# Graph attention layer with layer norms, residuals and a GELU feed-forward

A Trainium2 kernel in raw Bass, and a series of changes to it. Each change is traced through the code, then its result is given.

The kernel first normalises `x` in groups of 512 rows, projects it to `wh` and to the two attention terms in `sd`, and starts to split the scaled node values into three bf16 parts in `vals`, which is completed during the first row group. A narrow pass then goes over row groups and units of four column blocks. The gpsimd engine loads adjacency chunks into a ring of four `masks`, the tensor engine transposes them into `flipped`, the scalar and vector engines make `pos` and `neg`, and the tensor engine accumulates both sides in `acc`, while `finish_rows` completes the previous group. If the range of the destination scores exceeds `WIDE`, a dense pass recomputes every row with a max-subtracted softmax in buffers borrowed from the narrow pass. Hand-placed semaphores order all engines, and waits also order dependent instructions on the vector engine itself.

## The inputs

The reference program's inputs, by name, type and shape:

~~~text
x: float32 [8192, 256]
adj: int32 [8192, 8192]
L0_gnn_W: float32 [256, 32]
L0_gnn_a: float32 [64, 1]
L0_gnn_fc_w: float32 [256, 32]
L0_gnn_fc_b: float32 [256]
L0_gnn_ln1_g: float32 [256]
L0_gnn_ln1_b: float32 [256]
L0_gnn_ln2_g: float32 [256]
L0_gnn_ln2_b: float32 [256]
L0_gnn_fc1_w: float32 [512, 256]
L0_gnn_fc1_b: float32 [512]
L0_gnn_fc2_w: float32 [256, 512]
L0_gnn_fc2_b: float32 [256]
~~~

## The kernel

This version passes the check below.

~~~python
from contextlib import ExitStack
import concourse.bass as bass
from concourse import mybir
F32 = mybir.dt.float32
BF16 = mybir.dt.bfloat16
ALU = mybir.AluOpType
ACT = mybir.ActivationFunctionType
AX_X = mybir.AxisListType.X
RMAX = bass.bass_isa.ReduceOp.max
P = 128
ALPHA = 0.2
EPS = 1e-5
PARTS = 3
WIDE = 60.0
TINY = 1e-30
MASKED = -9e15
STEEP = 2.0 ** 40
def build_gat(nc, x, adj, w, w_t, a_pair, fc_t, fc_b, ln1_gb, ln2_gb, fc1_t, fc1_b, fc2_t, fc2_b, out):
    N, DIM = x.shape
    F = w.shape[1]
    FO = F + 1
    HID = fc1_t.shape[1]
    KC = DIM // P
    HC = HID // P
    JB = N // P
    ROWS = 512
    RB = ROWS // P
    GROUPS = N // ROWS
    UNIT = 4
    UNITS = JB // UNIT
    CHUNKS = UNITS // 2
    CCOLS = N // CHUNKS
    X_RING = 4
    RING = 4
    AHEAD = RING - 1
    W3 = PARTS * FO
    CONSTS = 6
    CONSTS_ALL = CONSTS + PARTS + 2
    NODE_STEPS = 6
    ATT_STEPS = 8
    BAT = 16
    x_v = x.rearrange("(n p) d -> p n d", p=P)
    adj_v = adj.rearrange("(n p) j -> p n j", p=P)
    out_v = out.rearrange("(n p) d -> p n d", p=P)
    with ExitStack() as ctx:
        def sb(name, shape, dt=F32):
            return ctx.enter_context(nc.sbuf_tensor(name, shape, dt))
        def pb(name, shape, dt=F32):
            return ctx.enter_context(nc.psum_tensor(name, shape, dt))
        def sem(name):
            return ctx.enter_context(nc.semaphore(name))
        w_aug = sb("w_aug", [P, KC, F + 2])
        w_tr = sb("w_tr", [F, DIM])
        a_sd = sb("a_sd", [F, 2])
        fc_sb = sb("fc_sb", [F, DIM])
        fcb_row = sb("fcb_row", [P, DIM])
        fc2b_row = sb("fc2b_row", [P, DIM])
        ln1 = sb("ln1", [P, 2, KC])
        ln2 = sb("ln2", [P, 2, KC])
        fc1_sb = sb("fc1_sb", [P, KC, HID])
        fc1b = sb("fc1b", [P, HC])
        fc2_sb = sb("fc2_sb", [P, HC, DIM])
        ident = sb("ident", [P, P])
        identb = sb("identb", [P, P], BF16)
        ones_n = sb("ones_n", [P, P])
        fold3 = sb("fold3", [W3, FO])
        minus_half = sb("minus_half", [P, RB])
        eps = sb("eps", [P, RB])
        scratch = sb("scratch", [P, 1])
        f_dst_range = sb("f_dst_range", [P, 1])
        wide = sb("wide", [P, 1])
        wh = sb("wh", [P, JB, FO])
        sd = sb("sd", [P, 2, JB])
        s_rows = sb("s_rows", [P, N])
        s_now = sb("s_now", [P, ROWS])
        s_turned = sb("s_turned", [JB, P])
        steep_d = sb("steep_d", [P, JB])
        edge = sb("edge", [P, 2])
        edge_all = sb("edge_all", [P, 2])
        d_shift = sb("d_shift", [P, JB])
        s_top = sb("s_top", [P, JB])
        s_guard = sb("s_guard", [P, JB])
        row_args = sb("row_args", [P, 2, JB])
        row_scale = sb("row_scale", [P, 2, JB])
        col_scale = sb("col_scale", [P, 2, JB])
        wh_sum = sb("wh_sum", [P, F])
        mean_row = sb("mean_row", [P, F])
        vals = [sb(f"vals{k}", [P, JB, W3], BF16) for k in range(2)]
        cut = [sb(f"cut{k}", [P, BAT, FO]) for k in range(2)]
        masks = [sb(f"masks{k}", [P, RB, CCOLS], BF16) for k in range(RING)]
        above = [sb(f"above{k}", [P, UNIT, ROWS], BF16) for k in range(2)]
        pos = [sb(f"pos{k}", [P, UNIT, ROWS], BF16) for k in range(2)]
        neg = [sb(f"neg{k}", [P, UNIT, ROWS], BF16) for k in range(2)]
        sums = sb("sums", [W3, 2, ROWS])
        scaled = [sb(f"scaled{k}", [P, RB, FO]) for k in range(2)]
        total = sb("total", [P, RB, FO])
        lonely = sb("lonely", [P, RB])
        lonely_mean = sb("lonely_mean", [P, RB, F])
        denom = sb("denom", [P, RB])
        inv_denom = sb("inv_denom", [P, RB])
        numer = sb("numer", [P, RB, F])
        att = sb("att", [P, RB, F])
        att_t = sb("att_t", [F, ROWS])
        x_in = [sb(f"x_in{k}", [P, RB, DIM]) for k in range(2)]
        x_fcb = x_in[1]
        x_mid = sb("x_mid", [P, RB, DIM])
        x_fc2b = sb("x_fc2b", [P, RB, DIM])
        h_n = sb("h_n", [P, RB, DIM])
        h_t = sb("h_t", [P, KC, ROWS])
        act_t = sb("act_t", [P, HC, ROWS])
        y_out = sb("y_out", [P, RB, DIM])
        stats = [sb(f"stats{k}", [P, RB, 6]) for k in range(2)]
        mean_var = [sb(f"mean_var{k}", [P, RB, 2]) for k in range(2)]
        var_eps = sb("var_eps", [P, RB])
        rstd = [sb(f"rstd{k}", [P, RB]) for k in range(2)]
        flipped = [pb(f"flipped{k}", [P, UNIT, ROWS], BF16) for k in range(2)]
        acc = [pb(f"acc{k}", [P, ROWS]) for k in range(2)]
        tail = [pb(f"tail{k}", [P, ROWS]) for k in range(2)]
        pre_x = [x_in[0], x_in[1], x_mid, x_fc2b]
        pre_h = [h_n[:], y_out[:]]
        pre_t = [h_t[:], act_t[:, 0:KC, :]]
        spare = flipped[0][:].rearrange("p j r -> p (j r)").bitcast(F32)
        pre_tail = [[tail[c][:] for c in range(KC)], [spare[:, c * ROWS:(c + 1) * ROWS] for c in range(KC)]]
        DENSE_COLS = 2 * ROWS
        DENSE_STEPS = N // DENSE_COLS
        HALF = N // 2
        dense_adj = [masks[k][:].rearrange("p r c -> p (r c)") for k in range(2)]
        scores = pos[0][:].rearrange("p j r -> p (j r)").bitcast(F32)
        ceiling = neg[0][:].rearrange("p j r -> p (j r)").bitcast(F32)
        weights_t = above[0][:].rearrange("p j r -> p (j r)").bitcast(F32)
        d_rows = s_rows
        dense_s = sb("dense_s", [P, 1])
        dense_tops = sb("dense_tops", [P, DENSE_STEPS])
        dense_top = sb("dense_top", [P, 1])
        s_dram = nc.dram_tensor("s_dram", [1, N], F32).ap()
        w_landed = sem("w_landed")
        gb_landed = sem("gb_landed")
        tail_w_landed = sem("tail_w_landed")
        x_landed = [sem(f"x_landed{k}") for k in range(X_RING)]
        consts = sem("consts")
        wa_ready = sem("wa_ready")
        wa_saved = sem("wa_saved")
        stat_step = sem("stat_step")
        stats_done = sem("stats_done")
        rstd_step = sem("rstd_step")
        rstd_done = sem("rstd_done")
        normed = sem("normed")
        h_flipped = sem("h_flipped")
        h_t_done = sem("h_t_done")
        projected = sem("projected")
        nodes_saved = sem("nodes_saved")
        s_flipped = sem("s_flipped")
        s_turned_ready = sem("s_turned_ready")
        s_written = sem("s_written")
        s_landed = [sem("s_landed_first"), sem("s_landed_rest")]
        node_step = sem("node_step")
        edges_local = sem("edges_local")
        edges_done = sem("edges_done")
        scales_ready = sem("scales_ready")
        wh_summed = sem("wh_summed")
        mean_ready = sem("mean_ready")
        mean_saved = sem("mean_saved")
        cut_step = sem("cut_step")
        vals_ready = sem("vals_ready")
        adj_landed = [sem(f"adj_landed{k}") for k in range(RING)]
        mask_ready = sem("mask_ready")
        chunk_flipped = sem("chunk_flipped")
        unit_flipped = sem("unit_flipped")
        rows_taken = sem("rows_taken")
        above_ready = sem("above_ready")
        pos_ready = sem("pos_ready")
        neg_ready = sem("neg_ready")
        unit_added = sem("unit_added")
        sums_saved = sem("sums_saved")
        folded = sem("folded")
        att_step = sem("att_step")
        att_flipped = sem("att_flipped")
        att_t_ready = sem("att_t_ready")
        proj_ready = sem("proj_ready")
        x_fcb_ready = sem("x_fcb_ready")
        x_mid_ready = sem("x_mid_ready")
        stats2_step = sem("stats2_step")
        stats2_done = sem("stats2_done")
        rstd2_step = sem("rstd2_step")
        rstd2_done = sem("rstd2_done")
        x_fc2b_ready = sem("x_fc2b_ready")
        normed2 = sem("normed2")
        h2_flipped = sem("h2_flipped")
        h2_t_done = sem("h2_t_done")
        fc1_ready = sem("fc1_ready")
        gelu_done = sem("gelu_done")
        fc2_ready = sem("fc2_ready")
        y_ready = sem("y_ready")
        y_stored = sem("y_stored")
        x2_landed = sem("x2_landed")
        wide_ready = sem("wide_ready")
        d_flipped = sem("d_flipped")
        d_turned_ready = sem("d_turned_ready")
        d_written = sem("d_written")
        d_landed = sem("d_landed")
        dense_landed = sem("dense_landed")
        dense_step = sem("dense_step")
        dense_scores = sem("dense_scores")
        dense_exps = sem("dense_exps")
        dense_flipped = sem("dense_flipped")
        dense_copied = sem("dense_copied")
        dense_added = sem("dense_added")
        def over_groups(eng, body):
            body(0, first=True)
            with eng.Fori(1, GROUPS - 1) as g:
                body(g)
            body(GROUPS - 1, last=True)
        def over_turns(eng, body):
            body(0, first=True)
            with eng.Fori(1, GROUPS // X_RING - 1) as i:
                body(i)
            body(GROUPS // X_RING - 1, last=True)
        def if_wide(eng):
            eng.wait_ge(wide_ready, 1)
            return eng.If(eng.value_load(wide[0:1, 0:1].bitcast(mybir.dt.int32)) != 0)
        block = ctx.enter_context(nc.Block())
        @block.sync
        def _(sp):
            def load_x(to, n):
                return sp.dma_start(to[:], x_v[:, bass.ds(n * RB, RB), :])
            load_x(pre_x[0], 0).then_inc(x_landed[0], 16)
            sp.dma_start(w_tr[:], w_t).then_inc(w_landed, 16)
            sp.dma_start(a_sd[:], a_pair).then_inc(w_landed, 16)
            sp.dma_start(ln1[:], ln1_gb).then_inc(gb_landed, 16)
            sp.dma_start(w_aug[:, :, 0:F], w.rearrange("(c p) f -> p c f", p=P)).then_inc(w_landed, 16)
            for k in range(1, X_RING):
                load_x(pre_x[k], k).then_inc(x_landed[k], 16)
            sp.dma_start(ln2[:], ln2_gb).then_inc(tail_w_landed, 16)
            sp.dma_start(fc1b[:], fc1_b).then_inc(tail_w_landed, 16)
            sp.dma_start(fc_sb[:], fc_t).then_inc(tail_w_landed, 16)
            sp.dma_start(fc1_sb[:], fc1_t.rearrange("(c p) h -> p c h", p=P)).then_inc(tail_w_landed, 16)
            sp.dma_start(fc2_sb[:], fc2_t.rearrange("(c p) d -> p c d", p=P)).then_inc(tail_w_landed, 16)
            sp.dma_start(fcb_row[:], fc_b.to_broadcast([P, DIM])).then_inc(tail_w_landed, 16)
            sp.dma_start(fc2b_row[:], fc2_b.to_broadcast([P, DIM])).then_inc(tail_w_landed, 16)
            with sp.Fori(1, GROUPS // X_RING) as i:
                for k in range(X_RING):
                    sp.wait_ge(normed, (i - 1) * X_RING + k + 1)
                    load_x(pre_x[k], i * X_RING + k).then_inc(x_landed[k], 16)
            def store(q, part, at):
                half = RB // 2
                sp.wait_ge(y_ready, q * 2 + part + 1)
                sp.dma_start(out_v[:, bass.ds(at * RB + part * half, half), :],
                             y_out[:, part * half:(part + 1) * half, :]).then_inc(y_stored, 16)
            def finish(q, at, first=False):
                if not first:
                    sp.wait_ge(x_fcb_ready, q)
                    sp.wait_ge(y_stored, q * 2 * 16)
                load_x(x_in[0], at).then_inc(x2_landed, 16)
                store(q, 0, at)
                store(q, 1, at)
            sp.wait_ge(s_turned_ready, 1)
            sp.dma_start(s_dram.rearrange("a (b p) -> (a b) p", p=P), s_turned[:]).then_inc(s_written, 16)
            sp.wait_ge(s_written, 16)
            for k, at in enumerate((slice(0, ROWS), slice(ROWS, N))):
                sp.dma_start(s_rows[:, at], s_dram[:, at].to_broadcast([P, at.stop - at.start]))\
                    .then_inc(s_landed[k], 16)
            finish(0, 0, first=True)
            with sp.Fori(1, GROUPS) as q:
                finish(q, q)
            sp.wait_ge(y_stored, 16 * 2 * GROUPS)
            with if_wide(sp):
                sp.wait_ge(d_turned_ready, 1)
                sp.dma_start(s_dram.rearrange("a (b p) -> (a b) p", p=P), s_turned[:]).then_inc(d_written, 16)
                sp.wait_ge(d_written, 16)
                sp.wait_ge(rows_taken, GROUPS)
                sp.dma_start(d_rows[:], s_dram.to_broadcast([P, N])).then_inc(d_landed, 16)
                with sp.Fori(0, GROUPS) as g:
                    finish(GROUPS + g, g)
                sp.wait_ge(y_stored, 16 * 4 * GROUPS)
        @block.gpsimd
        def _(pool):
            def load_chunk(g, c):
                pool.dma_start(masks[c % RING][:], adj_v[:, bass.ds(g * RB, RB), c * CCOLS:(c + 1) * CCOLS])\
                    .then_inc(adj_landed[c % RING], 16)
            nc.gpsimd.memset(ident[:], 0.0).then_inc(consts, 1)
            nc.gpsimd.memset(fold3[:], 0.0).then_inc(consts, 1)
            nc.gpsimd.memset(minus_half[:], -0.5).then_inc(consts, 1)
            nc.gpsimd.memset(eps[:], EPS).then_inc(consts, 1)
            nc.gpsimd.memset(wh[:, :, F:FO], 1.0).then_inc(consts, 1)
            nc.gpsimd.memset(ones_n[:], 1.0 / N).then_inc(consts, 1)
            pool.wait_ge(consts, CONSTS)
            nc.gpsimd.affine_select(out=ident[:], in_=ident[:], compare_op=ALU.not_equal, fill=1.0,
                                    base=0, pattern=[[-1, P]], channel_multiplier=1).then_inc(consts, 1)
            for part in range(PARTS):
                nc.gpsimd.affine_select(out=fold3[:], in_=fold3[:], compare_op=ALU.not_equal, fill=1.0,
                                        base=-part * FO, pattern=[[-1, FO]], channel_multiplier=1)\
                    .then_inc(consts, 1)
                pool.wait_ge(consts, CONSTS + 2 + part)
            nc.gpsimd.tensor_copy(identb[:], ident[:]).then_inc(consts, 1)
            for c in range(AHEAD):
                load_chunk(0, c)
            def inverse_deviation(step, base, mv, to, done):
                nc.gpsimd.tensor_tensor(var_eps[:], mv[:, :, 1], eps[:], ALU.add).then_inc(step, 1)
                pool.wait_ge(step, base + 1)
                nc.gpsimd.tensor_tensor(to[:], var_eps[:], minus_half[:], ALU.pow).then_inc(done, 1)
                pool.wait_ge(done, base + 1)
            with pool.Fori(0, GROUPS // X_RING) as i:
                for k in range(X_RING):
                    t = i * X_RING + k
                    pool.wait_ge(stats_done, t + 1)
                    inverse_deviation(rstd_step, t, mean_var[k % 2], rstd[k % 2], rstd_done)
            pool.wait_ge(edges_local, 2)
            nc.gpsimd.partition_all_reduce(edge_all[:], edge[:], P, RMAX).then_inc(edges_done, 1)
            pool.wait_ge(tail_w_landed, 7 * 16)
            def body(g, first=False, last=False):
                q = g - 1
                for c in range(CHUNKS):
                    if not (last and c + AHEAD >= CHUNKS):
                        if not (first and c == 0):
                            pool.wait_ge(chunk_flipped, g * CHUNKS + c)
                        ahead = c + AHEAD
                        load_chunk(g + ahead // CHUNKS, ahead % CHUNKS)
                    if not first:
                        finish_rows(q, c)
            def finish_rows(q, c):
                if c == 0:
                    pool.wait_ge(x2_landed, 16 * (q + 1))
                    nc.gpsimd.tensor_tensor(x_fcb[:], x_in[0][:],
                                            fcb_row[:].unsqueeze(1).to_broadcast([P, RB, DIM]),
                                            ALU.add).then_inc(x_fcb_ready, 1)
                if c == 2:
                    pool.wait_ge(stats2_done, q + 1)
                    inverse_deviation(rstd2_step, q, mean_var[0], rstd[0], rstd2_done)
                    pool.wait_ge(x_mid_ready, q + 1)
                    nc.gpsimd.tensor_tensor(x_fc2b[:], x_mid[:],
                                            fc2b_row[:].unsqueeze(1).to_broadcast([P, RB, DIM]),
                                            ALU.add).then_inc(x_fc2b_ready, 1)
            over_groups(pool, body)
            for c in range(CHUNKS):
                finish_rows(GROUPS - 1, c)
            with if_wide(pool):
                pool.wait_ge(chunk_flipped, GROUPS * CHUNKS)
                with pool.Fori(0, GROUPS) as g:
                    with pool.Fori(0, RB) as r:
                        n = g * RB + r
                        pool.wait_ge(att_step, GROUPS * ATT_STEPS + n * (ATT_STEPS // RB))
                        for k in range(2):
                            pool.dma_start(dense_adj[k], adj_v[:, n, k * HALF:(k + 1) * HALF])\
                                .then_inc(dense_landed, 16)
                    for c in range(CHUNKS):
                        finish_rows(GROUPS + g, c)
        def affine_flip(to, got, gb, ready):
            for c in range(KC):
                last = nc.scalar.activation(to[:, c, :], got[c], ACT.Identity,
                                            bias=gb[:, 1, c:c + 1], scale=gb[:, 0, c:c + 1])
            last.then_inc(ready, 1)
        @block.scalar
        def _(act):
            act.wait_ge(wa_ready, 1)
            for c in range(KC):
                last = nc.scalar.activation(w_aug[:, c, F:F + 2], acc[1][:, 2 * c:2 * c + 2], ACT.Copy)
            last.then_inc(wa_saved, 1)
            def save_nodes(t, k):
                got = acc[k][:, 0:RB * (F + 2)].rearrange("p (r f) -> p r f", r=RB)
                nc.scalar.activation(wh[:, bass.ds(t * RB, RB), 0:F], got[:, :, 0:F], ACT.Copy)
                nc.scalar.activation(sd[:, :, bass.ds(t * RB, RB)],
                                     got[:, :, F:F + 2].rearrange("p r k -> p k r"), ACT.Copy)\
                    .then_inc(nodes_saved, 1)
            act.wait_ge(consts, CONSTS_ALL)
            act.wait_ge(gb_landed, 16)
            def turn(i, first=False, last=False):
                for k in range(X_RING):
                    t = i * X_RING + k
                    if not (first and k == 0):
                        act.wait_ge(projected, t)
                    act.wait_ge(h_flipped, t + 1)
                    affine_flip(pre_t[k % 2], pre_tail[k % 2], ln1, h_t_done)
                    if not (first and k == 0):
                        save_nodes(t - 1, (k - 1) % 2)
            over_turns(act, turn)
            act.wait_ge(projected, GROUPS)
            save_nodes(GROUPS - 1, 1)
            act.wait_ge(s_flipped, 1)
            nc.scalar.activation(s_turned[:], tail[1][0:JB, 0:P], ACT.Copy).then_inc(s_turned_ready, 1)
            act.wait_ge(node_step, NODE_STEPS)
            nc.scalar.activation(col_scale[:, 0, :], d_shift[:], ACT.Exp)
            nc.scalar.activation(col_scale[:, 1, :], d_shift[:], ACT.Exp, scale=ALPHA)
            nc.scalar.activation(row_scale[:], row_args[:], ACT.Exp).then_inc(scales_ready, 1)
            nc.scalar.preload_act_table(ACT.Gelu)
            def mark(g, u):
                for j in range(UNIT):
                    jb = u * UNIT + j
                    last = nc.scalar.activation(above[u % 2][:, j, :], s_now[:],
                                                ACT.Relu, bias=steep_d[:, jb:jb + 1])
                last.then_inc(above_ready, 1)
            def finish_rows(q, u):
                if u == 0:
                    act.wait_ge(unit_added, (q + 1) * UNITS)
                    for k in range(2):
                        last = nc.scalar.activation(sums[:, k, :], acc[k][0:W3, :], ACT.Copy)
                    last.then_inc(sums_saved, 1)
                if u == 3:
                    act.wait_ge(att_flipped, q + 1)
                    nc.scalar.activation(att_t[:], tail[1][0:F, :], ACT.Copy).then_inc(att_t_ready, 1)
                if u == 7:
                    act.wait_ge(h2_flipped, q + 1)
                    affine_flip(h_t, [t[:] for t in tail], ln2, h2_t_done)
                if 8 <= u < 8 + HC:
                    m = u - 8
                    act.wait_ge(fc1_ready, q * HC + m + 1)
                    nc.scalar.activation(act_t[:, m, :], tail[m % 2][:], ACT.Gelu,
                                         bias=fc1b[:, m:m + 1]).then_inc(gelu_done, 1)
            def body(g, first=False, last=False):
                for u in range(UNITS):
                    if not (last and u == UNITS - 1):
                        if u == UNITS - 1:
                            act.wait_ge(rows_taken, g + 2)
                        if not (first and u == 0):
                            act.wait_ge(pos_ready, g * UNITS + u)
                        nxt = u + 1
                        mark(g + nxt // UNITS, nxt % UNITS)
                    if not first:
                        finish_rows(g - 1, u)
            act.wait_ge(tail_w_landed, 7 * 16)
            act.wait_ge(rows_taken, 1)
            mark(0, 0)
            over_groups(act, body)
            for u in range(UNITS):
                finish_rows(GROUPS - 1, u)
            with if_wide(act):
                act.wait_ge(s_written, 16)
                act.wait_ge(d_flipped, 1)
                nc.scalar.activation(s_turned[:], tail[1][0:JB, 0:P], ACT.Copy).then_inc(d_turned_ready, 1)
                with act.Fori(0, GROUPS) as g:
                    with act.Fori(0, RB) as r:
                        with act.Fori(0, DENSE_STEPS) as c:
                            K = (g * RB + r) * DENSE_STEPS + c
                            act.wait_ge(dense_scores, K + 1)
                            nc.scalar.activation(scores, scores, ACT.Exp, bias=dense_top[:])\
                                .then_inc(dense_exps, 1)
                            act.wait_ge(dense_flipped, K + 1)
                            for k in range(2):
                                last = nc.scalar.activation(weights_t[:, k * ROWS:(k + 1) * ROWS],
                                                            tail[k][:], ACT.Copy)
                            last.then_inc(dense_copied, 1)
                    for u in range(1, UNITS):
                        finish_rows(GROUPS + g, u)
        @block.tensor
        def _(pe):
            pe.wait_ge(w_landed, 3 * 16)
            for c in range(KC):
                last = nc.tensor.matmul(acc[1][:, 2 * c:2 * c + 2], w_tr[:, c * P:(c + 1) * P], a_sd[:],
                                        start=True, stop=True)
            last.then_inc(wa_ready, 1)
            pe.wait_ge(consts, CONSTS_ALL)
            pe.wait_ge(wa_saved, 1)
            def flip_rows(rows, to, done):
                for c in range(KC):
                    for r in range(RB):
                        last = nc.tensor.transpose(to[c][:, r * P:(r + 1) * P],
                                                   rows[:, r, c * P:(c + 1) * P], ident[:])
                last.then_inc(done, 1)
            def flip_group(t, k, free=None):
                pe.wait_ge(normed, t + 1)
                if free is not None:
                    pe.wait_ge(h_t_done, free)
                flip_rows(pre_h[k], pre_tail[k], h_flipped)
            def project(t, k, free=None):
                pe.wait_ge(h_t_done, t + 1)
                if free is not None:
                    pe.wait_ge(nodes_saved, free)
                for r in range(RB):
                    for c in range(KC):
                        last = nc.tensor.matmul(acc[k][:, r * (F + 2):(r + 1) * (F + 2)],
                                                pre_t[k][:, c, r * P:(r + 1) * P], w_aug[:, c, :],
                                                start=(c == 0), stop=(c == KC - 1))
                last.then_inc(projected, 1)
            def turn(i, first=False, last=False):
                for k in range(X_RING):
                    t = i * X_RING + k
                    if not (last and k == X_RING - 1):
                        flip_group(t + 1, (k + 1) % 2, None if first and k == 0 else t)
                    project(t, k % 2, None if first and k < 2 else t - 1)
            flip_group(0, 0)
            over_turns(pe, turn)
            pe.wait_ge(nodes_saved, GROUPS)
            nc.tensor.transpose(tail[1][0:JB, 0:P], sd[:, 0, :], ident[:]).then_inc(s_flipped, 1)
            pe.wait_ge(wh_summed, 1)
            nc.tensor.matmul(tail[0][:, 0:F], ones_n[:], wh_sum[:], start=True, stop=True).then_inc(mean_ready, 1)
            pe.wait_ge(mean_saved, 1)
            def flip(g, u):
                c = u // 2
                if u % 2 == 0:
                    pe.wait_ge(mask_ready, g * CHUNKS + c + 1)
                for j in range(UNIT):
                    col = (u % 2 * UNIT + j) * P
                    for r in range(RB):
                        last = nc.tensor.transpose(flipped[u % 2][:, j, r * P:(r + 1) * P],
                                                   masks[c % RING][:, r, col:col + P], identb[:])
                last.then_inc(unit_flipped, 1)
                if u % 2:
                    pe.wait_ge(unit_flipped, g * UNITS + u + 1)
                    pe.sem_inc(chunk_flipped, 1)
            def add(g, u):
                for k, side, ready in ((0, pos, pos_ready), (1, neg, neg_ready)):
                    pe.wait_ge(ready, g * UNITS + u + 1)
                    for j in range(UNIT):
                        jb = u * UNIT + j
                        last = nc.tensor.matmul(acc[k][0:W3, :], vals[k][:, jb, :], side[u % 2][:, j, :],
                                                start=(jb == 0), stop=(jb == JB - 1))
                last.then_inc(unit_added, 1)
            def finish_rows(q, u):
                if u == 1:
                    pe.wait_ge(sums_saved, q + 1)
                    for r in range(RB):
                        for k in range(2):
                            last = nc.tensor.matmul(tail[0][:, (2 * r + k) * FO:(2 * r + k + 1) * FO],
                                                    sums[:, k, r * P:(r + 1) * P], fold3[:],
                                                    start=True, stop=True)
                    last.then_inc(folded, 1)
                if u == 3:
                    pe.wait_ge(att_step, (q + 1) * ATT_STEPS)
                    for r in range(RB):
                        last = nc.tensor.transpose(tail[1][0:F, r * P:(r + 1) * P], att[:, r, :], ident[:])
                    last.then_inc(att_flipped, 1)
                if u == 4:
                    pe.wait_ge(att_t_ready, q + 1)
                    for r in range(RB):
                        last = nc.tensor.matmul(tail[r // 2][:, r % 2 * DIM:(r % 2 + 1) * DIM],
                                                att_t[:, r * P:(r + 1) * P], fc_sb[:], start=True, stop=True)
                    last.then_inc(proj_ready, 1)
                if u == 7:
                    pe.wait_ge(normed2, q + 1)
                    flip_rows(h_n, tail, h2_flipped)
                if 8 <= u < 8 + HC:
                    m = u - 8
                    pe.wait_ge(h2_t_done, q + 1)
                    if m >= 2:
                        pe.wait_ge(gelu_done, q * HC + m - 1)
                    for c in range(KC):
                        last = nc.tensor.matmul(tail[m % 2][:], fc1_sb[:, c, m * P:(m + 1) * P], h_t[:, c, :],
                                                start=(c == 0), stop=(c == KC - 1))
                    last.then_inc(fc1_ready, 1)
                if 12 <= u < 15:
                    pe.wait_ge(gelu_done, (q + 1) * HC)
                    for r in ((0,), (1,), (2, 3))[u - 12]:
                        for m in range(HC):
                            last = nc.tensor.matmul(tail[r // 2][:, r % 2 * DIM:(r % 2 + 1) * DIM],
                                                    act_t[:, m, r * P:(r + 1) * P], fc2_sb[:, m, :],
                                                    start=(m == 0), stop=(m == HC - 1))
                    if u > 12:
                        last.then_inc(fc2_ready, 1)
            def body(g, first=False, last=False):
                for u in range(UNITS):
                    if not (first and u < 2):
                        pe.wait_ge(neg_ready, g * UNITS + u - 1)
                    flip(g, u)
                    if u > 0:
                        if u == 1 and not first:
                            pe.wait_ge(sums_saved, g)
                        if first and (u - 1) % (BAT // UNIT) == 0:
                            pe.wait_ge(vals_ready, (u - 1) // (BAT // UNIT) + 1)
                        add(g, u - 1)
                    elif not first:
                        add(g - 1, UNITS - 1)
                    if not first:
                        finish_rows(g - 1, u)
            over_groups(pe, body)
            add(GROUPS - 1, UNITS - 1)
            pe.wait_ge(tail_w_landed, 7 * 16)
            for u in range(UNITS):
                finish_rows(GROUPS - 1, u)
            with if_wide(pe):
                pe.wait_ge(y_ready, 2 * GROUPS)
                nc.tensor.transpose(tail[1][0:JB, 0:P], sd[:, 1, :], ident[:]).then_inc(d_flipped, 1)
                with pe.Fori(0, GROUPS) as g:
                    with pe.Fori(0, RB) as r:
                        for c in range(DENSE_STEPS):
                            K = (g * RB + r) * DENSE_STEPS + c
                            blocks = DENSE_COLS // P
                            pe.wait_ge(dense_exps, K + 1)
                            for b in range(blocks):
                                last = nc.tensor.transpose(tail[b // RB][:, b % RB * P:(b % RB + 1) * P],
                                                           scores[:, b * P:(b + 1) * P], ident[:])
                            last.then_inc(dense_flipped, 1)
                            pe.wait_ge(dense_copied, K + 1)
                            for b in range(blocks):
                                jb = c * blocks + b
                                last = nc.tensor.matmul(acc[0][:, 0:FO], weights_t[:, b * P:(b + 1) * P],
                                                        wh[:, jb, :], start=(jb == 0), stop=(jb == JB - 1))
                            last.then_inc(dense_added, 1)
                    for u in range(2, UNITS):
                        finish_rows(GROUPS + g, u)
        @block.vector
        def _(dve):
            def row_stats(xt, st, mv, step, base, done):
                for r in range(RB):
                    last = nc.vector.bn_stats(st[:, r, :], xt[:, r, :])
                last.then_inc(step, 1)
                dve.wait_ge(step, base + 1)
                nc.vector.memset(scratch[:], 0.0)
                for r in range(RB):
                    last = nc.vector.bn_aggr(mv[:, r, :], st[:, r, :])
                last.then_inc(done, 1)
            def normalise(xt, to, mv, rs, done):
                for r in range(RB):
                    last = nc.vector.tensor_scalar(to[:, r, :], xt[:, r, :], mv[:, r, 0:1], rs[:, r:r + 1],
                                                   ALU.subtract, ALU.mult)
                last.then_inc(done, 1)
            def stats_of(i, k):
                dve.wait_ge(x_landed[k], i * 16 + 16)
                row_stats(pre_x[k], stats[k % 2], mean_var[k % 2], stat_step, i * X_RING + k, stats_done)
            def turn(i, first=False, last=False):
                for k in range(X_RING):
                    t = i * X_RING + k
                    if not (last and k == X_RING - 1):
                        stats_of(i + (k + 1) // X_RING, (k + 1) % X_RING)
                    dve.wait_ge(rstd_done, t + 1)
                    dve.wait_ge(stats_done, t + 1)
                    if not (first and k < 2):
                        dve.wait_ge(h_flipped, t - 1)
                    normalise(pre_x[k], pre_h[k % 2], mean_var[k % 2], rstd[k % 2], normed)
            stats_of(0, 0)
            over_turns(dve, turn)
            steps = [0]
            def node(ins):
                steps[0] += 1
                ins.then_inc(node_step, 1)
                dve.wait_ge(node_step, steps[0])
            dve.wait_ge(nodes_saved, GROUPS)
            nc.vector.reduce_max(edge[:, 0:1], sd[:, 1, :], AX_X).then_inc(edges_local, 1)
            nc.vector.tensor_reduce(edge[:, 1:2], sd[:, 1, :], AX_X, ALU.min, negate=True)\
                .then_inc(edges_local, 1)
            nc.vector.reduce_sum(wh_sum[:], wh[:, :, 0:F].rearrange("p n f -> p f n"), AX_X).then_inc(wh_summed, 1)
            node(nc.vector.tensor_scalar(steep_d[:], sd[:, 1, :], STEEP, None, ALU.mult))
            dve.wait_ge(edges_done, 1)
            node(nc.vector.tensor_scalar(d_shift[:], sd[:, 1, :], edge_all[:, 0:1], None, ALU.subtract))
            node(nc.vector.tensor_scalar(s_top[:], sd[:, 0, :], edge_all[:, 0:1], None, ALU.add))
            node(nc.vector.scalar_tensor_tensor(out=s_guard[:], in0=s_top[:], scalar=ALPHA, in1=s_top[:],
                                                op0=ALU.mult, op1=ALU.max))
            node(nc.vector.tensor_tensor(row_args[:, 0, :], s_top[:], s_guard[:], ALU.subtract))
            node(nc.vector.scalar_tensor_tensor(out=row_args[:, 1, :], in0=s_top[:], scalar=ALPHA,
                                                in1=s_guard[:], op0=ALU.mult, op1=ALU.subtract))
            assert steps[0] == NODE_STEPS
            dve.wait_ge(mean_ready, 1)
            nc.vector.tensor_copy(mean_row[:], tail[0][:, 0:F]).then_inc(mean_saved, 1)
            dve.wait_ge(scales_ready, 1)
            cuts = [0]
            def part(ins):
                cuts[0] += 1
                ins.then_inc(cut_step, 1)
                dve.wait_ge(cut_step, cuts[0])
            def cut_values(b):
                at = slice(b * BAT, (b + 1) * BAT)
                for k in range(2):
                    hi, mid, lo = (vals[k][:, at, n * FO:(n + 1) * FO] for n in range(PARTS))
                    part(nc.vector.tensor_tensor(cut[0][:], wh[:, at, :],
                                                 col_scale[:, k, at].unsqueeze(2).to_broadcast([P, BAT, FO]),
                                                 ALU.mult))
                    part(nc.vector.tensor_copy(hi, cut[0][:]))
                    part(nc.vector.tensor_tensor(cut[1][:], cut[0][:], hi, ALU.subtract))
                    part(nc.vector.tensor_copy(mid, cut[1][:]))
                    last = nc.vector.tensor_tensor(lo, cut[1][:], mid, ALU.subtract)
                    if k == 0:
                        part(last)
                    else:
                        last.then_inc(vals_ready, 1)
                        dve.wait_ge(vals_ready, b + 1)
            cut_values(0)
            node(nc.vector.tensor_tensor(f_dst_range[:], edge_all[:, 0:1], edge_all[:, 1:2], ALU.add))
            nc.vector.tensor_scalar(wide[:], f_dst_range[:], WIDE, None, ALU.is_gt).then_inc(wide_ready, 1)
            def clean(g, c):
                dve.wait_ge(adj_landed[c % RING], (g * (CHUNKS // RING) + c // RING + 1) * 16)
                m = masks[c % RING]
                nc.vector.tensor_scalar(m[:], m[:], 0.0, 1.0, ALU.max, ALU.min).then_inc(mask_ready, 1)
            def take_rows(g):
                nc.vector.tensor_scalar(s_now[:], s_rows[:, bass.ds(g * ROWS, ROWS)], STEEP, None, ALU.mult)\
                    .then_inc(rows_taken, 1)
            def finish_rows(q, u):
                if u == 2:
                    dve.wait_ge(folded, q + 1)
                    got = tail[0][:, 0:RB * 2 * FO].rearrange("p (r k f) -> p r k f", r=RB, k=2)
                    n = [0]
                    def step(ins):
                        n[0] += 1
                        ins.then_inc(att_step, 1)
                        dve.wait_ge(att_step, q * ATT_STEPS + n[0])
                    for k in range(2):
                        step(nc.vector.tensor_tensor(
                            scaled[k][:], got[:, :, k, :],
                            row_scale[:, k, bass.ds(q * RB, RB)].unsqueeze(2).to_broadcast([P, RB, FO]),
                            ALU.mult))
                    step(nc.vector.tensor_tensor(total[:], scaled[0][:], scaled[1][:], ALU.add))
                    step(nc.vector.tensor_scalar(lonely[:], total[:, :, F], 0.0, None, ALU.is_equal))
                    nc.vector.tensor_tensor(lonely_mean[:], lonely[:].unsqueeze(2).to_broadcast([P, RB, F]),
                                            mean_row[:].unsqueeze(1).to_broadcast([P, RB, F]), ALU.mult)
                    step(nc.vector.scalar_tensor_tensor(out=denom[:], in0=total[:, :, F], scalar=TINY,
                                                        in1=lonely[:], op0=ALU.max, op1=ALU.add))
                    step(nc.vector.reciprocal(inv_denom[:], denom[:]))
                    step(nc.vector.tensor_tensor(numer[:], total[:, :, 0:F], lonely_mean[:], ALU.add))
                    step(nc.vector.tensor_tensor(att[:], numer[:],
                                                 inv_denom[:].unsqueeze(2).to_broadcast([P, RB, F]), ALU.mult))
                    assert n[0] == ATT_STEPS
                if u == 5:
                    dve.wait_ge(proj_ready, q + 1)
                    dve.wait_ge(x_fcb_ready, q + 1)
                    for k in range(2):
                        rows = slice(k * RB // 2, (k + 1) * RB // 2)
                        last = nc.vector.tensor_tensor(x_mid[:, rows, :],
                                                       tail[k][:].rearrange("p (r d) -> p r d", d=DIM),
                                                       x_fcb[:, rows, :], ALU.add)
                    last.then_inc(x_mid_ready, 1)
                    dve.wait_ge(x_mid_ready, q + 1)
                    row_stats(x_mid, stats[0], mean_var[0], stats2_step, q, stats2_done)
                if u == 7:
                    dve.wait_ge(rstd2_done, q + 1)
                    dve.wait_ge(stats2_done, q + 1)
                    normalise(x_mid, h_n, mean_var[0], rstd[0], normed2)
                if u in (14, 15):
                    k = u - 14
                    rows = slice(k * RB // 2, (k + 1) * RB // 2)
                    dve.wait_ge(fc2_ready, q * 2 + k + 1)
                    dve.wait_ge(x_fc2b_ready, q + 1)
                    nc.vector.tensor_tensor(y_out[:, rows, :], tail[k][:].rearrange("p (r d) -> p r d", d=DIM),
                                            x_fc2b[:, rows, :], ALU.add).then_inc(y_ready, 1)
            def body(g, first=False, last=False):
                for u in range(UNITS):
                    if u % 2 == 0 and not (last and u == UNITS - 2):
                        c = u // 2 + 1
                        clean(g + c // CHUNKS, c % CHUNKS)
                    if first and u % (BAT // UNIT) == 0 and u + BAT // UNIT < UNITS:
                        cut_values(u * UNIT // BAT + 1)
                    if first and u == UNITS - 1:
                        dve.wait_ge(s_landed[1], 16)
                    if u == UNITS - 1 and not last:
                        dve.wait_ge(above_ready, (g + 1) * UNITS)
                        take_rows(g + 1)
                    if not first:
                        finish_rows(g - 1, u)
                    U = g * UNITS + u
                    dve.wait_ge(unit_flipped, U + 1)
                    dve.wait_ge(above_ready, U + 1)
                    if not (first and u < 2):
                        dve.wait_ge(unit_added, U - 1)
                    nc.vector.tensor_tensor(pos[u % 2][:], above[u % 2][:], flipped[u % 2][:], ALU.min)\
                        .then_inc(pos_ready, 1)
                    dve.wait_ge(pos_ready, U + 1)
                    nc.vector.tensor_tensor(neg[u % 2][:], flipped[u % 2][:], pos[u % 2][:], ALU.subtract)\
                        .then_inc(neg_ready, 1)
            clean(0, 0)
            dve.wait_ge(s_landed[0], 16)
            take_rows(0)
            over_groups(dve, body)
            for u in range(UNITS):
                finish_rows(GROUPS - 1, u)
            def dense_row_block(n, r):
                PER_BLOCK = 1 + DENSE_STEPS * (5 + 3) + 2
                count = [0]
                def step(ins):
                    count[0] += 1
                    ins.then_inc(dense_step, 1)
                    dve.wait_ge(dense_step, n * PER_BLOCK + count[0])
                def masked_scores(c):
                    half, at = divmod(c * DENSE_COLS, HALF)
                    step(nc.vector.tensor_scalar(scores, d_rows[:, c * DENSE_COLS:(c + 1) * DENSE_COLS],
                                                 dense_s[:], None, ALU.add))
                    step(nc.vector.scalar_tensor_tensor(out=scores, in0=scores, scalar=ALPHA, in1=scores,
                                                        op0=ALU.mult, op1=ALU.max))
                    step(nc.vector.tensor_scalar(ceiling, dense_adj[half][:, at:at + DENSE_COLS],
                                                 -2.0 * MASKED, MASKED, ALU.mult, ALU.add))
                    return nc.vector.tensor_tensor(scores, scores, ceiling, ALU.min)
                dve.wait_ge(dense_landed, (n + 1) * 32)
                nc.vector.tensor_copy(dense_s[:], sd[:, 0, bass.ds(n, 1)])
                for k in range(2):
                    last = nc.vector.tensor_scalar(dense_adj[k], dense_adj[k], 0.0, 1.0, ALU.max, ALU.min)
                step(last)
                for c in range(DENSE_STEPS):
                    step(masked_scores(c))
                    step(nc.vector.reduce_max(dense_tops[:, c:c + 1], scores, AX_X))
                step(nc.vector.tensor_reduce(dense_top[:], dense_tops[:], AX_X, ALU.max, negate=True))
                for c in range(DENSE_STEPS):
                    if c > 0:
                        dve.wait_ge(dense_flipped, n * DENSE_STEPS + c)
                    masked_scores(c).then_inc(dense_scores, 1)
                    dve.wait_ge(dense_scores, n * DENSE_STEPS + c + 1)
                dve.wait_ge(dense_added, (n + 1) * DENSE_STEPS)
                step(nc.vector.reciprocal(inv_denom[:, 0:1], acc[0][:, F:FO]))
                nc.vector.tensor_scalar(att[:, bass.ds(r, 1), :].rearrange("p r f -> p (r f)"),
                                        acc[0][:, 0:F], inv_denom[:, 0:1], None, ALU.mult)\
                    .then_inc(att_step, ATT_STEPS // RB)
                assert count[0] == PER_BLOCK
                dve.wait_ge(att_step, GROUPS * ATT_STEPS + (n + 1) * (ATT_STEPS // RB))
            with if_wide(dve):
                dve.wait_ge(d_landed, 16)
                with dve.Fori(0, GROUPS) as g:
                    with dve.Fori(0, RB) as r:
                        dense_row_block(g * RB + r, r)
                    for u in range(3, UNITS):
                        finish_rows(GROUPS + g, u)
def kernel(x, adj, L0_gnn_W, L0_gnn_a, L0_gnn_fc_w, L0_gnn_fc_b, L0_gnn_ln1_g, L0_gnn_ln1_b,
           L0_gnn_ln2_g, L0_gnn_ln2_b, L0_gnn_fc1_w, L0_gnn_fc1_b, L0_gnn_fc2_w, L0_gnn_fc2_b):
    import numpy as np
    import concourse.bacc as bacc
    from concourse.bass_utils import run_bass_kernel_spmd
    def columns(v):
        return np.asarray(v).reshape(-1, P).T
    laid = {
        "x": np.asarray(x),
        "adj": np.asarray(adj),
        "w": np.asarray(L0_gnn_W),
        "w_t": np.asarray(L0_gnn_W).T,
        "a_pair": np.asarray(L0_gnn_a).reshape(2, -1).T,
        "fc_t": np.asarray(L0_gnn_fc_w).T,
        "fc_b": np.asarray(L0_gnn_fc_b)[None, :],
        "ln1_gb": np.stack([columns(L0_gnn_ln1_g), columns(L0_gnn_ln1_b)], axis=1),
        "ln2_gb": np.stack([columns(L0_gnn_ln2_g), columns(L0_gnn_ln2_b)], axis=1),
        "fc1_t": np.asarray(L0_gnn_fc1_w).T,
        "fc1_b": columns(L0_gnn_fc1_b),
        "fc2_t": np.asarray(L0_gnn_fc2_w).T,
        "fc2_b": np.asarray(L0_gnn_fc2_b)[None, :],
    }
    nc = bacc.Bacc("TRN2", target_bir_lowering=False, num_devices=1)
    arrays, args = {}, []
    for name, v in laid.items():
        arrays[f"in_{name}"] = np.ascontiguousarray(v)
        args.append(nc.dram_tensor(f"in_{name}", v.shape, mybir.dt.from_np(v.dtype), kind="ExternalInput").ap())
    out = nc.dram_tensor("out", laid["x"].shape, F32, kind="ExternalOutput").ap()
    build_gat(nc, *args, out)
    r = run_bass_kernel_spmd(nc, [arrays], core_ids=[0])
    return r.results[0]["out"]
~~~

## The check

Each version is built for the chip and then run in the instruction-level simulator with its race detector on. The run must end, and the outputs must be finite and agree with the reference within bounds. A version can fail by a data race (a PSUM bank conflict among them), a semaphore race, a deadlock, NaN or inf, wrong values, a read of memory that it has not written, or a refusal by the build. The simulator fills memory that was never written with NaN and refuses most reads of bytes that still belong to an earlier tile.

## Change 1, to the kernel above

~~~diff
--- before.py
+++ after.py
@@ -224,14 +224,14 @@
             def load_x(to, n):
                 return sp.dma_start(to[:], x_v[:, bass.ds(n * RB, RB), :])
             load_x(pre_x[0], 0).then_inc(x_landed[0], 16)
+            sp.dma_start(w_aug[:, :, 0:F], w.rearrange("(c p) f -> p c f", p=P)).then_inc(w_landed, 16)
             sp.dma_start(w_tr[:], w_t).then_inc(w_landed, 16)
             sp.dma_start(a_sd[:], a_pair).then_inc(w_landed, 16)
-            sp.dma_start(ln1[:], ln1_gb).then_inc(gb_landed, 16)
-            sp.dma_start(w_aug[:, :, 0:F], w.rearrange("(c p) f -> p c f", p=P)).then_inc(w_landed, 16)
             for k in range(1, X_RING):
                 load_x(pre_x[k], k).then_inc(x_landed[k], 16)
-            sp.dma_start(ln2[:], ln2_gb).then_inc(tail_w_landed, 16)
-            sp.dma_start(fc1b[:], fc1_b).then_inc(tail_w_landed, 16)
+            sp.dma_start(ln1[:], ln1_gb).then_inc(gb_landed, 16)
+            sp.dma_start(ln2[:], ln2_gb).then_inc(gb_landed, 16)
+            sp.dma_start(fc1b[:], fc1_b).then_inc(gb_landed, 16)
             sp.dma_start(fc_sb[:], fc_t).then_inc(tail_w_landed, 16)
             sp.dma_start(fc1_sb[:], fc1_t.rearrange("(c p) h -> p c h", p=P)).then_inc(tail_w_landed, 16)
             sp.dma_start(fc2_sb[:], fc2_t.rearrange("(c p) d -> p c d", p=P)).then_inc(tail_w_landed, 16)
@@ -277,11 +277,13 @@
             def load_chunk(g, c):
                 pool.dma_start(masks[c % RING][:], adj_v[:, bass.ds(g * RB, RB), c * CCOLS:(c + 1) * CCOLS])\
                     .then_inc(adj_landed[c % RING], 16)
+            for c in range(AHEAD):
+                load_chunk(0, c)
             nc.gpsimd.memset(ident[:], 0.0).then_inc(consts, 1)
             nc.gpsimd.memset(fold3[:], 0.0).then_inc(consts, 1)
             nc.gpsimd.memset(minus_half[:], -0.5).then_inc(consts, 1)
             nc.gpsimd.memset(eps[:], EPS).then_inc(consts, 1)
-            nc.gpsimd.memset(wh[:, :, F:FO], 1.0).then_inc(consts, 1)
+            nc.gpsimd.memset(wh[:], 1.0).then_inc(consts, 1)
             nc.gpsimd.memset(ones_n[:], 1.0 / N).then_inc(consts, 1)
             pool.wait_ge(consts, CONSTS)
             nc.gpsimd.affine_select(out=ident[:], in_=ident[:], compare_op=ALU.not_equal, fill=1.0,
@@ -292,8 +294,6 @@
                     .then_inc(consts, 1)
                 pool.wait_ge(consts, CONSTS + 2 + part)
             nc.gpsimd.tensor_copy(identb[:], ident[:]).then_inc(consts, 1)
-            for c in range(AHEAD):
-                load_chunk(0, c)
             def inverse_deviation(step, base, mv, to, done):
                 nc.gpsimd.tensor_tensor(var_eps[:], mv[:, :, 1], eps[:], ALU.add).then_inc(step, 1)
                 pool.wait_ge(step, base + 1)
@@ -306,7 +306,7 @@
                     inverse_deviation(rstd_step, t, mean_var[k % 2], rstd[k % 2], rstd_done)
             pool.wait_ge(edges_local, 2)
             nc.gpsimd.partition_all_reduce(edge_all[:], edge[:], P, RMAX).then_inc(edges_done, 1)
-            pool.wait_ge(tail_w_landed, 7 * 16)
+            pool.wait_ge(tail_w_landed, 5 * 16)
             def body(g, first=False, last=False):
                 q = g - 1
                 for c in range(CHUNKS):
@@ -351,6 +351,7 @@
             last.then_inc(ready, 1)
         @block.scalar
         def _(act):
+            act.wait_ge(gb_landed, 3 * 16)
             act.wait_ge(wa_ready, 1)
             for c in range(KC):
                 last = nc.scalar.activation(w_aug[:, c, F:F + 2], acc[1][:, 2 * c:2 * c + 2], ACT.Copy)
@@ -362,7 +363,6 @@
                                      got[:, :, F:F + 2].rearrange("p r k -> p k r"), ACT.Copy)\
                     .then_inc(nodes_saved, 1)
             act.wait_ge(consts, CONSTS_ALL)
-            act.wait_ge(gb_landed, 16)
             def turn(i, first=False, last=False):
                 for k in range(X_RING):
                     t = i * X_RING + k
@@ -416,7 +416,6 @@
                         mark(g + nxt // UNITS, nxt % UNITS)
                     if not first:
                         finish_rows(g - 1, u)
-            act.wait_ge(tail_w_landed, 7 * 16)
             act.wait_ge(rows_taken, 1)
             mark(0, 0)
             over_groups(act, body)
@@ -562,7 +561,7 @@
                         finish_rows(g - 1, u)
             over_groups(pe, body)
             add(GROUPS - 1, UNITS - 1)
-            pe.wait_ge(tail_w_landed, 7 * 16)
+            pe.wait_ge(tail_w_landed, 5 * 16)
             for u in range(UNITS):
                 finish_rows(GROUPS - 1, u)
             with if_wide(pe):
@@ -615,6 +614,7 @@
                     if not (first and k < 2):
                         dve.wait_ge(h_flipped, t - 1)
                     normalise(pre_x[k], pre_h[k % 2], mean_var[k % 2], rstd[k % 2], normed)
+            dve.wait_ge(consts, CONSTS_ALL)
             stats_of(0, 0)
             over_turns(dve, turn)
             steps = [0]
@@ -689,8 +689,7 @@
                     step(nc.vector.tensor_scalar(lonely[:], total[:, :, F], 0.0, None, ALU.is_equal))
                     nc.vector.tensor_tensor(lonely_mean[:], lonely[:].unsqueeze(2).to_broadcast([P, RB, F]),
                                             mean_row[:].unsqueeze(1).to_broadcast([P, RB, F]), ALU.mult)
-                    step(nc.vector.scalar_tensor_tensor(out=denom[:], in0=total[:, :, F], scalar=TINY,
-                                                        in1=lonely[:], op0=ALU.max, op1=ALU.add))
+                    step(nc.vector.tensor_tensor(denom[:], total[:, :, F], lonely[:], ALU.add))
                     step(nc.vector.reciprocal(inv_denom[:], denom[:]))
                     step(nc.vector.tensor_tensor(numer[:], total[:, :, 0:F], lonely_mean[:], ALU.add))
                     step(nc.vector.tensor_tensor(att[:], numer[:],
~~~

The change reorders the weight and adjacency loads, moves `ln2` and `fc1b` onto `gb_landed`, lowers or removes the `tail_w_landed` waits, fills all of `wh` with 1.0 and drops `TINY` from `denom`. Two things are to be checked: whether every matmul in `over_groups` reading `fc_sb`, `fc1_sb` or `fc2_sb` is ordered after its load, and whether the memset of `wh` finishes before `save_nodes` writes there.

`fc_sb`, `fc1_sb`, `fc2_sb`, `fcb_row` and `fc2b_row` remain on `tail_w_landed`, which reaches 80. The tensor engine's own wait stands after `over_groups(pe, body)`, but the gpsimd engine passes `pool.wait_ge(tail_w_landed, 5 * 16)` before it loads chunk 3 of group 0. That load's `adj_landed` gates `clean`, whose `mask_ready` gates `flip(0, 6)`. The first weight read is in `finish_rows(0, 4)`, during group 1, so it follows the loads. `ln2` and `fc1b` are covered by `act.wait_ge(gb_landed, 3 * 16)`, with three loads behind it.

The memset of `wh` carries one `consts` increment among 6 memsets, 1 select on `ident`, 3 on `fold3` and 1 copy: 11. `CONSTS_ALL` is 6 + 3 + 2 = 11, and the scalar engine awaits it before `turn`, so before `save_nodes`.

With a range within `WIDE`, a row with neighbours has a denominator of at least exp(-60), about 9e-27, far above `TINY`; a lonely row gets 0 + 1. Wider ranges are recomputed by the dense path.

Verdict: it passes the check.

Result: the version passed the check.

## Change 2, on top of change 1

~~~diff
--- before.py
+++ after.py
@@ -11,8 +11,7 @@
 ALPHA = 0.2
 EPS = 1e-5
 PARTS = 3
-WIDE = 60.0
-TINY = 1e-30
+WIDE = -1.0
 MASKED = -9e15
 STEEP = 2.0 ** 40
 def build_gat(nc, x, adj, w, w_t, a_pair, fc_t, fc_b, ln1_gb, ln2_gb, fc1_t, fc1_b, fc2_t, fc2_b, out):
@@ -198,6 +197,7 @@
         d_turned_ready = sem("d_turned_ready")
         d_written = sem("d_written")
         d_landed = sem("d_landed")
+        dense_free = sem("dense_free")
         dense_landed = sem("dense_landed")
         dense_step = sem("dense_step")
         dense_scores = sem("dense_scores")
@@ -338,7 +338,7 @@
                 with pool.Fori(0, GROUPS) as g:
                     with pool.Fori(0, RB) as r:
                         n = g * RB + r
-                        pool.wait_ge(att_step, GROUPS * ATT_STEPS + n * (ATT_STEPS // RB))
+                        pool.wait_ge(dense_free, n + 1)
                         for k in range(2):
                             pool.dma_start(dense_adj[k], adj_v[:, n, k * HALF:(k + 1) * HALF])\
                                 .then_inc(dense_landed, 16)
@@ -754,6 +754,7 @@
                     count[0] += 1
                     ins.then_inc(dense_step, 1)
                     dve.wait_ge(dense_step, n * PER_BLOCK + count[0])
+                    nc.vector.memset(scratch[:], 0.0)
                 def masked_scores(c):
                     half, at = divmod(c * DENSE_COLS, HALF)
                     step(nc.vector.tensor_scalar(scores, d_rows[:, c * DENSE_COLS:(c + 1) * DENSE_COLS],
@@ -764,6 +765,7 @@
                                                  -2.0 * MASKED, MASKED, ALU.mult, ALU.add))
                     return nc.vector.tensor_tensor(scores, scores, ceiling, ALU.min)
                 dve.wait_ge(dense_landed, (n + 1) * 32)
+                nc.vector.memset(scratch[:], 0.0)
                 nc.vector.tensor_copy(dense_s[:], sd[:, 0, bass.ds(n, 1)])
                 for k in range(2):
                     last = nc.vector.tensor_scalar(dense_adj[k], dense_adj[k], 0.0, 1.0, ALU.max, ALU.min)
@@ -784,7 +786,9 @@
                     .then_inc(att_step, ATT_STEPS // RB)
                 assert count[0] == PER_BLOCK
                 dve.wait_ge(att_step, GROUPS * ATT_STEPS + (n + 1) * (ATT_STEPS // RB))
+                nc.vector.memset(scratch[:], 0.0).then_inc(dense_free, 1)
             with if_wide(dve):
+                nc.vector.memset(scratch[:], 0.0).then_inc(dense_free, 1)
                 dve.wait_ge(d_landed, 16)
                 with dve.Fori(0, GROUPS) as g:
                     with dve.Fori(0, RB) as r:
~~~

The change sets `WIDE` to -1.0, deletes `TINY`, gates the dense adjacency loads on a new semaphore `dense_free`, and adds memsets of `scratch` in the dense path. Two things are to be checked: whether `dense_free` lets each load into `dense_adj` start only after the vector engine's last read of the previous rows, and whether the dense path's accesses to `scores`, `dense_top` and `acc[0]` are all ordered.

`dense_free` gets 1 from the memset heading `with if_wide(dve):` and 1 from the memset ending each block. Loads for block n wait for n + 1, so n blocks have ended, each past its `att_step` wait and its stepped reads of `dense_adj`. Two loads of 16 make `(n + 1) * 32`, and a later load cannot count early.

`scores` passes from `dense_scores` to the exp, `dense_exps`, the transposes and `dense_flipped`. The vector engine awaits `n * DENSE_STEPS + c` before rewriting chunk c > 0, and `dense_added` before the next block. `dense_top` is stepped before `dense_scores`. `acc[0]` is read after all `DENSE_STEPS` of the block's `dense_added`, and the next block's matmuls descend from a `dense_scores` issued after the `att_step` wait.

Each memset in `step` follows a wait on an instruction issued after the previous memset. The one after `dense_landed` is ordered through `dense_free` and the load, and for the first block of a later group, which follows the memset in `row_stats`, also through `stats2_done`. A range is never negative, so `WIDE` of -1.0 always selects this ordered path.

Verdict: it passes the check.

Result: the version passed the check.

## Change 3, on top of change 1

~~~diff
--- before.py
+++ after.py
@@ -11,8 +11,7 @@
 ALPHA = 0.2
 EPS = 1e-5
 PARTS = 3
-WIDE = 60.0
-TINY = 1e-30
+WIDE = -1.0
 MASKED = -9e15
 STEEP = 2.0 ** 40
 def build_gat(nc, x, adj, w, w_t, a_pair, fc_t, fc_b, ln1_gb, ln2_gb, fc1_t, fc1_b, fc2_t, fc2_b, out):
@@ -416,6 +415,7 @@
                         mark(g + nxt // UNITS, nxt % UNITS)
                     if not first:
                         finish_rows(g - 1, u)
+            act.wait_ge(tail_w_landed, 7 * 16)
             act.wait_ge(rows_taken, 1)
             mark(0, 0)
             over_groups(act, body)
~~~

The change sets `WIDE` to -1.0, deletes `TINY`, and adds a wait for `tail_w_landed` at `7 * 16` on the scalar engine before `mark(0, 0)`. Two things are to be checked: whether the DMAs that increment `tail_w_landed` bring it to the value awaited, and whether the dense path, with `att_step` gating its loads into `dense_adj`, is fully ordered for every input that enters it.

Five loads increment `tail_w_landed`: `fc_sb`, `fc1_sb`, `fc2_sb`, `fcb_row` and `fc2b_row`. At 16 each it ends at 80, because the version it starts from put `ln2` and `fc1b` on `gb_landed`. The new `act.wait_ge(tail_w_landed, 7 * 16)` asks for 112, so the scalar engine stops for good before `mark(0, 0)`.

`above_ready` then stays 0, and the vector engine stops at `dve.wait_ge(above_ready, U + 1)` with U = 0. `pos_ready` stays 0. The tensor engine flips units 0 and 1 and stops in `add(0, 0)`. `chunk_flipped` is left at 1, so the gpsimd engine stops waiting for 2. The sync engine waits for `y_ready` 1. No engine can move.

The dense loads wait for 8 counts of `att_step` per narrow group plus 2 per finished block, which places them after the stepped reads of `dense_adj`. `WIDE` of -1.0 admits every input, but all of it lies beyond `over_groups`, which deadlocks. `denom` does not use `TINY`.

Verdict: it deadlocks.

Result: the version deadlocked.

~~~text
DeadlockException: Deadlock detected!
simulate(): machine quiescent with 23 timeline(s) still parked — deadlock:
  The program has branches, so an instruction said to be still to come may never run.
  Core 0: ACT is stuck at I-627 (EventSemaphore, just before kernel.py
~~~

## Change 4, on top of change 2

~~~diff
--- before.py
+++ after.py
@@ -765,7 +765,6 @@
                                                  -2.0 * MASKED, MASKED, ALU.mult, ALU.add))
                     return nc.vector.tensor_tensor(scores, scores, ceiling, ALU.min)
                 dve.wait_ge(dense_landed, (n + 1) * 32)
-                nc.vector.memset(scratch[:], 0.0)
                 nc.vector.tensor_copy(dense_s[:], sd[:, 0, bass.ds(n, 1)])
                 for k in range(2):
                     last = nc.vector.tensor_scalar(dense_adj[k], dense_adj[k], 0.0, 1.0, ALU.max, ALU.min)
@@ -777,9 +776,12 @@
                 for c in range(DENSE_STEPS):
                     if c > 0:
                         dve.wait_ge(dense_flipped, n * DENSE_STEPS + c)
+                        nc.vector.memset(scratch[:], 0.0)
                     masked_scores(c).then_inc(dense_scores, 1)
                     dve.wait_ge(dense_scores, n * DENSE_STEPS + c + 1)
+                    nc.vector.memset(scratch[:], 0.0)
                 dve.wait_ge(dense_added, (n + 1) * DENSE_STEPS)
+                nc.vector.memset(scratch[:], 0.0)
                 step(nc.vector.reciprocal(inv_denom[:, 0:1], acc[0][:, F:FO]))
                 nc.vector.tensor_scalar(att[:, bass.ds(r, 1), :].rearrange("p r f -> p (r f)"),
                                         acc[0][:, 0:F], inv_denom[:, 0:1], None, ALU.mult)\
~~~

The change removes the memset of `scratch` after the `dense_landed` wait and adds memsets after the `dense_flipped`, `dense_scores` and `dense_added` waits, with `WIDE` still -1.0. Two things are to be checked: whether the clamping of `dense_adj` is ordered after both loads without that memset, and whether each rewrite of `scores` comes after the scalar and tensor engines have finished with the previous chunk.

Each block's two loads add 16 apiece to `dense_landed`, and `dve.wait_ge(dense_landed, (n + 1) * 32)` remains. The copy into `dense_s` and the two clamps are issued behind it on a strict FIFO queue, so the removed memset carried no part of that order. The clamps follow both loads.

A rewrite of `scores` for c > 0 waits for `dense_flipped` at `n * DENSE_STEPS + c`. That count needs the transposes of chunk c - 1, which awaited `dense_exps`, so the scalar engine's in-place exp is finished as well. This place holds.

Now `scratch`. After chunk 0 of block 0 the vector engine awaits `dense_scores` and issues a memset with no increment. At c = 1 it awaits `dense_flipped` and at once issues the next memset of `scratch`. The awaited count grew out of `dense_scores`, raised by the `tensor_tensor` ahead of the first memset, so nothing covers that memset: two unordered writes, a race. The pair around `dense_added` has the same fault and is met later. Both write 0.0, so only the detector's rule is broken; a chip keeps the same bytes.

Verdict: it fails with a data race.

Result: the version failed with a data race.

~~~text
RaceCondition: Single-core race (core 0)
WRITE(scratch) without proper synchronization with prior op WRITE(scratch) which is DVE instruction #1427, but this WRITE is only synchronized with DVE instructions through #1426.
Prior Instruction I-4393 : DVE Memset wait:S[dense_scores]>=R[DVE_tmp_4390] out=[dt.float32@scratch_set:[[1, 128], [1, 1]]] mode=Const constant=0 
Current Instruction I-4395 : DVE Memset wait:S[dense_flipped]>=R[DVE_tmp_4390] out=[dt.float32@scratch_set:[[1, 128], [1, 1]]] mode=Const constant=0 
~~~

## Change 5, on top of change 1

~~~diff
--- before.py
+++ after.py
@@ -11,8 +11,7 @@
 ALPHA = 0.2
 EPS = 1e-5
 PARTS = 3
-WIDE = 60.0
-TINY = 1e-30
+WIDE = -1.0
 MASKED = -9e15
 STEEP = 2.0 ** 40
 def build_gat(nc, x, adj, w, w_t, a_pair, fc_t, fc_b, ln1_gb, ln2_gb, fc1_t, fc1_b, fc2_t, fc2_b, out):
@@ -561,7 +560,7 @@
                         finish_rows(g - 1, u)
             over_groups(pe, body)
             add(GROUPS - 1, UNITS - 1)
-            pe.wait_ge(tail_w_landed, 5 * 16)
+            pe.wait_ge(tail_w_landed, 7 * 16)
             for u in range(UNITS):
                 finish_rows(GROUPS - 1, u)
             with if_wide(pe):
~~~

The change sets `WIDE` to -1.0, deletes `TINY`, and raises the tensor engine's wait on `tail_w_landed` after `over_groups` from `5 * 16` to `7 * 16`. Two things are to be checked: whether the dense path, now selected by the new `WIDE`, orders its loads into `dense_adj` and its uses of `scores`, and whether the DMAs that increment `tail_w_landed` bring it to the value awaited.

The gpsimd engine loads `dense_adj` for block n after `att_step` reaches `GROUPS * ATT_STEPS + n * (ATT_STEPS // RB)`: 8 per narrow group, then 2 from each block's write of `att`, which follows that block's stepped reads of `dense_adj`. `scores` is rewritten after `dense_flipped`, and across blocks after `dense_added`. A range is never negative, so `WIDE` of -1.0 selects this path for every input, and its order holds.

`tail_w_landed` is raised by `fc_sb`, `fc1_sb`, `fc2_sb`, `fcb_row` and `fc2b_row`, 5 * 16 = 80. `pe.wait_ge(tail_w_landed, 7 * 16)` asks for 112. The tensor engine gets through `over_groups(pe, body)` and the last `add`, then stops.

Behind that wait stands its `finish_rows(GROUPS - 1, u)`. `folded` misses its last increment, so the vector engine stops at u == 2. `stats2_done` misses one and the gpsimd engine stops at c == 2. The scalar engine stops at u == 3 on `att_flipped`, and the sync engine on the last group's `y_ready`. None of them has another increment of `tail_w_landed` to give: deadlock, before the dense path.

Verdict: it deadlocks.

Result: the version deadlocked.

~~~text
DeadlockException: Deadlock detected!
simulate(): machine quiescent with 23 timeline(s) still parked — deadlock:
  core 0 I-157: parked on SemWait { wait: SyncWait { sync_type: semaphore, id: 164, ant_name: Some("y_ready"), wait_mode: sem_ge_reg, wait_value: None, wait_reg: Some("SP_tmp_154") }, receive_overhead_ns: 0 }
  core 0 I-2879: parked on SemWait { wait: SyncWait { sync_type: semaphore, id: 102, ant_name: Some("tail_w_landed"), wait_mode: sem_ge_imm, wait_value: Some(112), wait_reg: None }, receive_overhead_ns: 12 }
  core 0 I-4086: parked on SemWait { wait: SyncWait { sync_type: semaphore, id: 146, ant_name: Some("folded"), wait_mode: sem_ge_imm, wait_value: Some(16), wait_reg: None }, receive_overhead_ns: 7 }
[cut]
~~~
